# A change to a kernel

A Trainium2 kernel in raw Bass. Each change is traced through the code before it is run; then its result is given, and at the end why.

## The inputs

From the reference program:

~~~python
kernel_name = 'mk_sandwich_d2_jaxref_r4_773f9b'
~~~

The reference program's inputs, by name, type and shape:

~~~text
L0_attn_hidden_states: float32 [4, 512, 512]
L0_attn_in_proj_w: float32 [1024, 512]
L0_attn_gate_proj_w: float32 [1024, 512]
L0_attn_out_proj_w: float32 [512, 1024]
L0_attn_conv_weight: float32 [1024, 4]
L0_attn_conv_bias: float32 [1024]
L0_attn_dt_w: float32 [16, 64]
L0_attn_dt_b: float32 [16]
L0_attn_A_log: float32 [16, 64]
L0_attn_B: float32 [16, 64]
L0_attn_C: float32 [16, 64]
L0_attn_D: float32 [16, 64]
L0_ffn_gate_weight: float32 [8, 512]
L0_ffn_gate_up_weights: float32 [8, 704, 512]
L0_ffn_down_weights: float32 [8, 512, 352]
L0_ffn_shared_gate_up: float32 [1408, 512]
L0_ffn_shared_down: float32 [512, 704]
L1_attn_Wq: float32 [512, 2048]
L1_attn_Wk: float32 [512, 2048]
L1_attn_Wv: float32 [512, 2048]
L1_attn_Wa: float32 [512, 16]
L1_attn_ba: float32 [16]
L1_attn_Wb: float32 [512, 16]
L1_attn_bb: float32 [16]
L1_attn_Wg: float32 [512, 2048]
L1_attn_Wo: float32 [2048, 512]
L1_attn_qcw: float32 [2048, 4]
L1_attn_qcb: float32 [2048]
L1_attn_kcw: float32 [2048, 4]
L1_attn_kcb: float32 [2048]
L1_attn_vcw: float32 [2048, 4]
L1_attn_vcb: float32 [2048]
L1_attn_ln_w: float32 [128]
L1_attn_ln_b: float32 [128]
L1_ffn_switch_w: float32 [8, 262144]
L1_ffn_switch_b: float32 [8]
L1_ffn_w1: float32 [8, 32, 32]
L1_ffn_b1: float32 [8, 32]
L1_ffn_w2: float32 [8, 32, 32]
L1_ffn_b2: float32 [8, 32]
L1_ffn_w3: float32 [512, 512]
L1_ffn_b3: float32 [512]
~~~

## The kernel

This version passes the check below. Parts that the changes do not touch are left out, as marked.

~~~python
from contextlib import ExitStack
import concourse.bass as bass
from concourse import mybir
from concourse.alu_op_type import AluOpType as ALU
ACT = mybir.ActivationFunctionType
AX = mybir.AxisListType
F32 = mybir.dt.float32
U32 = mybir.dt.uint32
I32 = mybir.dt.int32
P = 128
DM = 512
KD = DM // P
NB = 4
SEQ = 512
TPB = SEQ // P
NT = NB * TPB
# ... lines 17 to 19 left out
TAPS = 4
# ... lines 21 to 26 left out
NH = 16
DH = 128
HG = 4
NG = NH // HG
# ... lines 31 to 40 left out
class Program:
    def __init__(self, nc, io):
        self.nc, self.io = nc, io
# ... lines 44 to 46 left out
    def sem(self, name):
        self.phase_sems.append(self.nc.alloc_semaphore(name=name))
        return self.phase_sems[-1]
    def swdge_sem(self, name):
        return self.lasting.enter_context(self.nc.semaphore(name))
# ... lines 52 to 59 left out
    def sb(self, stack, name, shape, dt=F32):
        return stack.enter_context(self.nc.sbuf_tensor(name, shape, dt))
    def ps(self, stack, name, shape, dt=F32):
        return stack.enter_context(self.nc.psum_tensor(name, shape, dt))
# ... lines 64 to 69 left out
    c["ident"] = pr.sb(stack, "ident", [P, P])
# ... lines 71 to 89 left out
def phase_ssm(pr, con, XT, s_gu0):
    nc, io = pr.nc, pr.io
# ... lines 92 to 95 left out
    with ExitStack() as st:
        sb = lambda n, s: pr.sb(st, "a_" + n, s)
        ps = lambda n, s: pr.ps(st, "a_ps_" + n, s)
        sem = lambda n: pr.sem("a_" + n)
# ... lines 100 to 109 left out
        soft = sb("soft", [P, 2, SEQ])
# ... lines 111 to 129 left out
        pj_ready, gt_ready, dt_ready, yo_ready = sem("pj_ready"), sem("gt_ready"), sem("dt_ready"), sem("yo_ready")
        tap_done = sem("tap_done")
        conv_step = sem("conv_step")
        gt_free = sem("gt_free")
        silu_done = sem("silu_done")
        soft_step = sem("soft_step")
# ... lines 136 to 308 left out
        def _(e):
# ... lines 310 to 318 left out
            def first(m):
# ... lines 320 to 323 left out
                e.activation(conv[:, c % 2, :], pj[c % 2][:, :], ACT.Identity, bias=conv_b[:, c:c + 1],
                             scale=conv_w[:, c, TAPS - 1:TAPS]).then_inc(tap_done, 1)
# ... lines 326 to 329 left out
            def silu(m):
                c = m % CT
                e.wait_ge(conv_step, (m + 1) * T1)
                if m >= CT:
                    e.wait_ge(drive_done, m - CT + 1)
                    e.wait_ge(skip_done, m - CT + 1)
                e.activation(xc[:, c, :], conv[:, c % 2, :], ACT.Silu).then_inc(silu_done, 1)
# ... lines 337 to 424 left out
        def _(e):
# ... lines 426 to 469 left out
            def taps(m):
                c = m % CT
                e.wait_ge(tap_done, m + 1)
                for s in range(1, TAPS):
                    if s > 1:
                        e.wait_ge(conv_step, m * T1 + s - 1)
                    o = conv[:, c % 2, s:SEQ]
                    e.scalar_tensor_tensor(o, pj[c % 2][:, 0:SEQ - s], conv_w[:, c, TAPS - 1 - s:TAPS - s], o,
                                           ALU.mult, ALU.add).then_inc(conv_step, 1)
# ... lines 479 to 617 left out
        sb = lambda n, s, dt: pr.sb(stack, "route_" + n, s, dt)
# ... lines 619 to 639 left out
def phase_moe_shared(pr, con, XT, w_gu, gu_loaded, rt, s_gu0, rows_in, kept):
    nc, io = pr.nc, pr.io
    NF = NSH * len(FT)
    with ExitStack() as st:
        sb = lambda n, s, dt=F32: pr.sb(st, "b_" + n, s, dt)
        ps = lambda n, s: pr.ps(st, "b_ps_" + n, s)
        sem = lambda n: pr.sem("b_" + n)
# ... lines 647 to 669 left out
        logits, earlier, in_tile = as_tiles(y_ps[0]), as_tiles(y_ps[1]), as_tiles(y_ps[2])
# ... lines 671 to 687 left out
        silu_done = sem("silu_done")
# ... lines 689 to 745 left out
        def _(e):
# ... lines 747 to 754 left out
                for dst, mask in ((earlier, "before"), (in_tile, "ones")):
# ... lines 756 to 774 left out
            def downs(b):
# ... lines 776 to 911 left out
def phase_moe_experts(pr, con, w_gu, gu_loaded, rt, rows_in, kept):
    nc, io = pr.nc, pr.io
    NF = len(FT)
    with ExitStack() as st:
        sb = lambda n, s, dt=F32: pr.sb(st, "x_" + n, s, dt)
        ps = lambda n, s: pr.ps(st, "x_ps_" + n, s)
        sem = lambda n: pr.sem("x_" + n)
# ... lines 919 to 932 left out
        silu_done = sem("silu_done")
# ... lines 934 to 1042 left out
class DeltaInput:
    def __init__(self, pr, stack):
        sb = lambda n, s: pr.sb(stack, "c_" + n, s)
        self.w = {m: sb("w_" + m, [P, KD, HG * DH]) for m in "gkqv"}
        self.conv_t = [sb(f"conv_t{i}", [P, 3, HG, TAPS + 1]) for i in range(2)]
        self.heads = {m: sb(f"{m}T0", [P, HG, SEQ]) for m in "kq"}
        self.heads["v"] = sb("vT", [P, HG, SEQ])
        self.xs0 = sb("xs0", [P, KD, SEQ])
# ... lines 1051 to 1054 left out
    def slot_out(n):
        return "kqv"[n % 3] if n < 11 else "kq"[(n + 1) % 2]
    def heads_out(self, n):
        return self.heads[self.slot_out(n)][:, :, :].rearrange("p h (c m) -> p (h c) m", m=P)
    def kept_out(self, n):
        return self.conv[:, n, :] if n < 4 else self.w["g"][:, n - 4, :]
def phase_moe_out(pr, con, XT, rt, tab, first, kept):
    nc, io = pr.nc, pr.io
    T1 = TAPS - 1
    UNITS = 3 * HG
    PJ = 3
    STAGES = 4
    with ExitStack() as st:
        sb = lambda n, s, dt=F32: pr.sb(st, "o_" + n, s, dt)
        sem = lambda n: pr.sem("o_" + n)
# ... lines 1070 to 1076 stand in the diff
        y_rs, x_rs = sb("y_rs", [P, TPB]), sb("x_rs", [P, TPB])
        y_nb, x_nb = sb("y_nb", [P, TPB]), sb("x_nb", [P, TPB])
        w_ab, bias = sb("w_ab", [P, KD, 2 * NH]), sb("bias", [P, 2 * NH])
        z, soft = sb("z", [P, NT, 2 * NH]), sb("soft", [P, NT, 2 * NH])
# ... lines 1081 to 1086 stand in the diff
        cum_ps = [cum_pairs[i][:, k, :] for i in range(2) for k in range(2)]
        pj = [pr.ps(st, f"o_ps_pj{i}", [P, SEQ]) for i in range(PJ)]
        shared_loaded, x_loaded = [sem(f"shared_loaded{i}") for i in range(2)], [sem(f"x_loaded{i}") for i in range(2)]
        w_loaded = {m: sem(f"w_{m}_loaded") for m in "kqv"}
        taps_loaded, ab_loaded = sem("taps_loaded"), sem("ab_loaded")
        picked_loaded = [[pr.swdge_sem(f"o_picked_loaded{i}{c}") for c in range(TPB)] for i in range(2)]
        half_sum, y_done = sem("half_sum"), sem("y_done")
# ... lines 1094 to 1097 left out
        x_stored, xt_stored = sem("x_stored"), sem("xt_stored")
        z_ready, z_done, soft_step = sem("z_ready"), sem("z_done"), sem("soft_step")
# ... lines 1100 to 1105 stand in the diff
        dest = lambda u: first.heads["kqv"[u // HG]][:, u % HG, :]
        @block.sync
        def _(e):
# ... lines 1109 to 1112 left out
            e.dma_start(w_ab[:, :, :], io["w_ab"]).then_inc(ab_loaded, 16)
            e.dma_start(bias[:, :], io["b_ab"].partition_broadcast(P)).then_inc(ab_loaded, 16)
            e.dma_start(first.conv_t[0][:, :, :, :], io["conv_t"][0]).then_inc(taps_loaded, 16)
            e.dma_start(first.w["k"][:, :, :], io["w_k"][0]).then_inc(w_loaded["k"], 16)
            load(1)
            for m in "qv":
                e.dma_start(first.w[m][:, :, :], io["w_" + m][0]).then_inc(w_loaded[m], 16)
            for b in range(NB):
# ... lines 1121 to 1123 left out
                e.dma_start(io["xt_d"][b], XT[:, b, :, :]).then_inc(xt_stored, 16)
                if b + 2 < NB:
                    e.wait_ge(y_done, TPB * (b + 1))
                    e.wait_ge(x_stored, 16 * (b + 1))
# ... lines 1128 to 1138 stand in the diff
        def _(e):
            for b in range(NB):
                if b >= 2:
                    e.wait_ge(y_done, TPB * (b - 1))
                for c in range(TPB):
                    for k in range(2):
                        n = b * TPB + c
# ... lines 1146 to 1151 stand in the diff
                b, c = downs[i]
                if i >= PJ:
# ... lines 1154 to 1159 left out
                mm.then_inc(down_ready, 1)
            def turn(b):
                for c in range(TPB):
# ... lines 1163 to 1166 left out
                    for k in range(KD):
                        mm = e.transpose(turned[c % 2][:, k, :], xn[:, c, k * P:(k + 1) * P], con["ident"][:, :])
                    mm.then_inc(turn_ready, 1)
# ... lines 1170 to 1175 stand in the diff
                                      start=(k == 0), stop=(k == KD - 1))
                mm.then_inc(z_ready, 1)
            def unit(u):
                m, h = "kqv"[u // HG], u % HG
                if h == 0:
                    e.wait_ge(w_loaded[m], 16)
                if u == 0:
                    e.wait_ge(xt_done, TPB)
                if u >= PJ:
                    e.wait_ge(conv_step, T1 * (u - PJ + 1))
                elif u == 0:
                    e.wait_ge(down_copied, len(downs))
                for k in range(KD):
                    mm = e.matmul(pj[u % PJ][:, :], first.w[m][:, k, h * DH:(h + 1) * DH], XT[:, 0, k, :],
                                  start=(k == 0), stop=(k == KD - 1))
                mm.then_inc(pj_ready, 1)
            for i in range(len(downs) - 1):
                down(i)
            for b in range(NB):
                if b > 0:
# ... lines 1196 to 1201 stand in the diff
                if b == 0:
                    unit(0)
# ... lines 1204 to 1216 stand in the diff
            mm.then_inc(rows_ready, 1)
        @block.scalar
        def _(e):
            def scale(b, src, dst, mv_ready, mv, ln, rs, nb, ln_done, rstd, offset, normed):
                e.wait_ge(mv_ready, TPB * (b + 1))
                e.activation(ln[:, :], mv[:, :, 1], ACT.Ln, bias=con["eps"][:, :]).then_inc(ln_done, 1)
                e.wait_ge(ln_done, b + 1)
                e.activation(rs[:, :], ln[:, :], ACT.Exp, scale=-0.5).then_inc(rstd, 1)
                e.wait_ge(rstd, b + 1)
                e.wait_ge(offset, b + 1)
                for c in range(TPB):
                    e.activation(dst[:, c, :], src[:, c, :], ACT.Identity, bias=nb[:, c:c + 1], scale=rs[:, c:c + 1]).then_inc(normed, 1)
# ... lines 1229 to 1236 left out
            def take_turned(b):
                for c in range(TPB):
                    e.wait_ge(turn_ready, b * TPB + c + 1)
                    e.activation(XT[:, b, :, c * P:(c + 1) * P], turned[c % 2][:, :, :], ACT.Copy).then_inc(xt_done, 1)
            def tap(u):
                m, h = u // HG, u % HG
                if u == 0:
                    e.wait_ge(taps_loaded, 16)
                e.wait_ge(pj_ready, u + 1)
                e.activation(dest(u), pj[u % PJ][:, :], ACT.Identity, bias=first.conv_t[0][:, m, h, TAPS:TAPS + 1],
                             scale=first.conv_t[0][:, m, h, TAPS - 1:TAPS]).then_inc(tap_done, 1)
            def silu(u):
                e.wait_ge(conv_step, T1 * (u + 1))
                e.activation(dest(u), dest(u), ACT.Silu).then_inc(silu_done, 1)
            def take_down(i):
                b, c = downs[i]
                e.wait_ge(down_ready, i + 1)
                if i >= STAGES:
                    e.wait_ge(down_stored[i % STAGES], 16 * (i // STAGES))
# ... lines 1256 to 1261 stand in the diff
            scale_y(0)
# ... lines 1263 to 1267 left out
            for b in range(1, NB):
                if b > 1:
                    tap(3 * b - 3)
                scale_y(b)
                tap(3 * b - 3 if b == 1 else 3 * b - 2)
                scale_x(b)
                if b == 1:
                    tap(1)
# ... lines 1276 to 1293 stand in the diff
            for i, name in enumerate(("decay_before", "decay_upto", "decay_all")):
                e.wait_ge(cum_ready, 2 if i == 0 else 4)
# ... lines 1296 to 1305 stand in the diff
                for c in range(TPB):
# ... lines 1307 to 1311 left out
            def offset(b, mv, rs, nb, rstd, done):
                e.wait_ge(rstd, b + 1)
                e.scalar_tensor_tensor(nb[:, :], mv[:, :, 0], -1.0, rs[:, :], ALU.mult, ALU.mult).then_inc(done, 1)
            def sums(b):
# ... lines 1316 to 1320 left out
                for c in range(TPB):
                    e.wait_ge(picked_loaded[i][c], 32 * (b // 2 + 1))
                    e.scalar_tensor_tensor(y[:, c, :], picked[i][0][:, c, :], weight(0, c), shared[i][:, c, :], ALU.mult, ALU.add).then_inc(half_sum, 1)
                    e.wait_ge(half_sum, TPB * b + c + 1)
                    e.scalar_tensor_tensor(y[:, c, :], picked[i][1][:, c, :], weight(1, c), y[:, c, :], ALU.mult, ALU.add).then_inc(y_done, 1)
                means(b, y, lambda c: e.wait_ge(y_done, TPB * b + c + 1), y_stats, y_st, y_means, y_mv)
# ... lines 1327 to 1333 left out
            def taps(u):
                m, h = u // HG, u % HG
                e.wait_ge(tap_done, u + 1)
                for s in range(1, TAPS):
                    if s > 1:
                        e.wait_ge(conv_step, T1 * u + s - 1)
                    o = dest(u)[:, s:SEQ]
                    e.scalar_tensor_tensor(o, pj[u % PJ][:, 0:SEQ - s], first.conv_t[0][:, m, h, TAPS - 1 - s:TAPS - s], o,
                                           ALU.mult, ALU.add).then_inc(conv_step, 1)
            x_shift = lambda b: offset(b, x_mv, x_rs, x_nb, x_rstd, x_offset)
            e.tensor_scalar(from_middle[:, :], con["upto"][:, :], con["upto"][:, P // 2 - 1:P // 2], None, ALU.subtract).then_inc(middle_made, 1)
            sums(0)
            residual(0)
# ... lines 1347 to 1352 stand in the diff
                    taps(3 * b - 3)
                residual(b)
# ... lines 1355 to 1367 stand in the diff
            e.wait_ge(soft_step, 3)
            for i, table in enumerate((log_decay, log_beta)):
# ... lines 1370 to 1380 stand in the diff
        gu_loaded = pr.sem("b_gu_loaded")
        rows_in = ExpertRows(pr, weights)
# ... lines 1383 to 1390 stand in the diff
    H4 = [P, HG, P]
    NR = NG * NB
    TAP_STEPS = TAPS - 1
    KEY_SCALE = DH ** -0.5
    CONVS = 3 * HG
    NL = len(LEVELS)
    NM = TPB * HG
    SUB_STEPS = 1 + 1 + 2 * (BB - 1) - 3
    BH = BB // 2
    RSTD_STEPS = 3
    PAIRS = TPB // 2
    HB = P // 2
    with ExitStack() as st:
        sb = lambda n, s: pr.sb(st, "c_" + n, s)
        ps = lambda n, s: pr.ps(st, "c_ps_" + n, s)
        sem = lambda n: pr.sem("c_" + n)
# ... lines 1407 to 1420 stand in the diff
        kd = sb("kd", [P, TPB - 1, HG, DH])
        S = sb("S", [P, HG, DH])
# ... lines 1423 to 1436 left out
        kk_ps, kq_ps, d_ps, z_ps, r_ps, t_ps = (ps(k, [P, SEQ]) for k in ("kk", "kq", "d", "z", "r", "t"))
# ... lines 1438 to 1446 left out
        upper_half, lower_half = slice(0, HB), slice(HB, P)
        bank_of = [[pj[(s + u + (u > HG + 1)) % 2] for u in range(CONVS)] for s in range(2)]
# ... lines 1449 to 1451 left out
        on_heads = lambda a, c: a[:, c, :].unsqueeze(2).to_broadcast(H4)
        of_round = io["cum_d"].rearrange("(r q) m -> r (q m)", r=NR)
        over_heads = lambda m: m[:, :].unsqueeze(1).to_broadcast(H4)
# ... lines 1455 to 1457 left out
        xs_loaded = [sem(f"xs_loaded{i}") for i in range(2)]
        ct_loaded = [sem(f"ct_loaded{i}") for i in range(2)]
        masks_made, cleared, halves_made = sem("masks_made"), sem("cleared"), sem("halves_made")
        before_scaled = sem("before_scaled")
# ... lines 1462 to 1468 stand in the diff
        corner_cut = sem("corner_cut")
# ... lines 1470 to 1487 left out
        wo_loaded, ahead_loaded = [sem(f"wo_loaded{g}") for g in range(NG)], [sem(f"ahead_loaded{n}") for n in range(AHEAD + 2)]
# ... lines 1489 to 1496 left out
        after_first = lambda r: r > 0
        @block.sync
        def _(e):
            e.dma_start(ln_w[:, :], io["ln_w"].partition_broadcast(P)).then_inc(ln_loaded, 16)
            e.dma_start(ln_b[:, :], io["ln_b"].partition_broadcast(P)).then_inc(ln_loaded, 16)
            def load_w(m, hg):
                e.dma_start(w[m][:, :, :], io["w_" + m][hg]).then_inc(w_loaded[m], 16)
            def w_here(m, hg):
                e.wait_ge(w_loaded[m], 16 * hg + 16)
                e.sem_inc(w_ready[m], NB)
            def load_round(q):
                e.dma_start(xs[q % 2][:, :, :], io["xt_d"][q % NB]).then_inc(xs_loaded[q % 2], 16)
# ... lines 1509 to 1520 stand in the diff
            for r in range(NR):
                hg = r // NB
                before_next = r % NB == NB - 2 and hg + 1 < NG
                if r + 1 < NR:
                    e.wait_ge(A_done, TPB * (r + 1))
                    e.wait_ge(kd_done, (TPB - 1) * (r + 1))
                    load_cum(r + 1)
                if before_next:
                    e.wait_ge(pj_ready, CONVS * (r + 1) + HG)
                    load_w("k", hg + 1)
                    w_here("k", hg + 1)
                if r + 2 < NR:
                    e.wait_ge(gp_ready, TPB * r + TPB)
                    e.wait_ge(conv_step, TAP_STEPS * (CONVS * (r + 1) + 2))
                    load_round(r + 2)
# ... lines 1536 to 1538 left out
                if before_next:
                    for i, m in ((1, "q"), (2, "v")):
                        e.wait_ge(pj_ready, CONVS * (r + 1) + HG * (i + 1))
# ... lines 1542 to 1551 left out
            for g in range(1, NG):
                e.wait_ge(pj_ready, CONVS * (NR - 1) + HG * g)
                if g < NG - 1:
# ... lines 1555 to 1558 left out
            load_w_o(NG - 1)
# ... lines 1560 to 1566 left out
            for n in (AHEAD, AHEAD + 1):
                e.wait_ge(ahead_loaded[n], 16)
# ... lines 1569 to 1575 stand in the diff
                for c in range(TPB):
                    e.tensor_tensor(G[:, c], G[:, c], over_heads(not_yet), ALU.add).then_inc(cum_masked, 1)
                for c in range(TPB):
                    e.wait_ge(cum_masked, TPB * r + c + 1)
                    e.tensor_tensor(G[:, c], G[:, c], on_heads(gain[r], c), ALU.add).then_inc(G_biased, 1)
# ... lines 1581 to 1584 left out
            def gate_out(q, buf, c):
# ... lines 1586 to 1589 left out
                for i, (b, op) in enumerate(((over_heads(ln_w), ALU.mult), (over_heads(ln_b), ALU.add), (gates[buf][:, c], ALU.mult))):
# ... lines 1591 to 1603 left out
            def set_up():
# ... lines 1605 to 1614 left out
                    e.affine_select(out=one_of[i], in_=one_of[i], compare_op=ALU.not_equal, fill=1.0, base=-i,
                                    pattern=[[1, BB], [-2, BH]], channel_multiplier=0).then_inc(masks_made, 1)
# ... lines 1617 to 1629 stand in the diff
        @block.tensor
        def _(e):
            def unit(q, xb, u, halves_=(0, 1), xs_at=None, ks=None):
                for half in halves_:
                    if half == 0:
                        if u == 0:
                            e.wait_ge(xs_loaded[xb], xs_at)
                        if u % HG == 0:
                            e.wait_ge(w_ready["kqv"[u // HG]], q + 1)
                        if u == HG - 1:
                            e.wait_ge(kd_done, (TPB - 1) * q)
                        elif u == HG:
                            e.wait_ge(g_copied, TPB * q)
                        elif u == HG + 1:
                            e.wait_ge(A_done, TPB * q)
                        elif u == HG + 2:
                            e.wait_ge(g_copied, TPB * q - 1)
                        elif u == HG + 3:
                            e.wait_ge(conv_step, TAP_STEPS * (CONVS * q + u))
                        else:
                            e.wait_ge(conv_step, TAP_STEPS * (CONVS * q + u + 1))
                    for k in ks or range(half * KD // 2, (half + 1) * KD // 2):
                        mm = e.matmul(bank_of[xb][u][:, :], w["kqv"[u // HG]][:, k, (u % HG) * DH:(u % HG + 1) * DH], xs[xb][:, k, :],
                                      start=(k == 0), stop=(k == KD - 1))
                mm.then_inc(pj_ready, 1) if k == KD - 1 else None
# ... lines 1655 to 1695 left out
            def a_round(r, buf, half, last=False):
# ... lines 1697 to 1706 left out
                e.wait_ge(silu_done, CONVS * r + 2 * HG + 4)
                for c in range(TPB):
# ... lines 1709 to 1717 left out
                    if c == TPB - 1:
                        next_unit(2)
                        if last:
                            out_part(0, range(NH - HG, NH))
                        gate_piece(r, buf, 0, last)
                    if c < TPB - 1:
                        if c > 0:
                            e.wait_ge(kd_done, r * (TPB - 1) + c)
                        for h in range(HG):
                            mm = e.transpose(r4[:, h, :], chunk(kT, h, c), con["ident"][:, :])
# ... lines 1728 to 1730 left out
                        else:
# ... lines 1732 to 1737 stand in the diff
                        e.wait_ge(v_done, n)
                    for h in range(HG):
                        mm = e.transpose(t4[:, h, :], chunk(vT, h, c), con["ident"][:, :])
# ... lines 1741 to 1745 left out
                def z_blocks():
                    e.wait_ge(T_done, 2 * (r + 1))
                    e.wait_ge(g_copied, TPB * r + 2)
                    if after_first(r):
# ... lines 1750 to 1873 left out
        def _(e):
# ... lines 1875 to 1877 left out
            def tap(q, buf, u, ct_at):
                m, h = u // HG, u % HG
                if u == 0:
                    e.wait_ge(ct_loaded[buf], ct_at)
                e.wait_ge(pj_ready, CONVS * q + u + 1)
                e.wait_ge(silu_done, CONVS * q + u + 1)
                e.activation(conv[:, u % 4, :], bank_of[buf][u][:, :], ACT.Identity, bias=conv_t[buf][:, m, h, TAPS:TAPS + 1],
                             scale=conv_t[buf][:, m, h, TAPS - 1:TAPS]).then_inc(tap_done, 1)
            def silu(q, buf, u):
                e.wait_ge(conv_step, TAP_STEPS * (CONVS * q + u + 3))
                e.activation(heads[buf]["kqv"[u // HG]][:, u % HG, :], conv[:, u % 4, :], ACT.Silu).then_inc(silu_done, 1)
# ... lines 1889 to 1894 left out
            def norm_root(q):
                step = q * RSTD_STEPS
# ... lines 1897 to 1900 left out
            def norm_apply(q, c):
                if c == 0:
                    e.wait_ge(o_rstd, (q + 1) * RSTD_STEPS)
                for h in range(HG):
                    i = c * HG + h
                    e.activation(o[:, c, h, :], o[:, c, h, :], ACT.Identity, bias=o_nb[:, i:i + 1],
                                 scale=o_rs[:, i:i + 1]).then_inc(o_normed, 1)
# ... lines 1908 to 1911 left out
            def a_round(r, buf, half, last=False):
# ... lines 1913 to 1918 left out
                def gains(c):
                    e.wait_ge(G_biased, r * TPB + c + 1)
                    e.activation(G[:, c], G[:, c], ACT.Exp).then_inc(G_done, 1)
                gains(0)
                for c in range(TPB):
# ... lines 1924 to 1927 left out
                    if not after_first(n):
                        e.wait_ge(cleared, 1)
                    for q in range(TPB):
                        on_q = slice(32 * q, 32 * q + 32)
                        e.activation(corners[on_q, c, :, :], negL[on_q, c, :, on_q], ACT.Copy).then_inc(corner_cut, 1)
                    if c != 1:
                        next_tap(max(c - 1, 0))
                    if c == 1 and after_first(r):
                        norm_root(r - 1)
# ... lines 1937 to 1942 stand in the diff
                for c in range(TPB - 1):
# ... lines 1944 to 1946 left out
                    e.activation(negv[:, c], t4, ACT.Copy, scale=-1.0).then_inc(v_done, 1)
                    if after_first(r):
# ... lines 1949 to 1951 left out
                e.activation(negv[:, TPB - 1], t4, ACT.Copy, scale=-1.0).then_inc(v_done, 1)
                if after_first(r):
                    norm_apply(r - 1, TPB - 1)
                next_tap(HG)
                def spread(dst, src, q, done):
                    on_q = slice(32 * q, 32 * q + 32)
                    e.activation(dst[on_q, :, :, on_q].rearrange("p c h m -> p (c h) m"),
                                 src[on_q].rearrange("p c h m -> p (c h) m"), ACT.Copy).then_inc(done, 1)
# ... lines 1960 to 1987 left out
                for c in range(TPB):
                    n = r * TPB + c
                    e.wait_ge(err_ready, n + 1)
                    e.activation(err[:, :, :], z4, ACT.Copy, scale=-1.0).then_inc(err_done, 1)
# ... lines 1992 to 2001 left out
                next_silu(CONVS - 2)
                next_tap(CONVS - 1)
            def tail(r, buf):
                a_round(r, buf, None, last=True)
                e.preload_act_table_set("natural_log_exp_and_others")
# ... lines 2007 to 2014 left out
            e.wait_ge(ot_stored, 16 * NR * TPB + 16)
# ... lines 2016 to 2022 stand in the diff
                e.tensor_scalar(lower[:, :], upper[:, :], -1.0, 1.0, ALU.mult, ALU.add).then_inc(halves_made, 1)
# ... lines 2024 to 2029 left out
            def taps(q, buf, u, ct_at):
                m, h = u // HG, u % HG
                if u == 0:
                    e.wait_ge(ct_loaded[buf], ct_at)
                e.wait_ge(tap_done, CONVS * q + u + 1)
                for s in range(1, TAPS):
                    if s > 1:
                        e.wait_ge(conv_step, (CONVS * q + u + 2) * TAP_STEPS + s - 1)
                    oc = conv[:, u % 4, s:SEQ]
                    e.scalar_tensor_tensor(oc, bank_of[buf][u][:, 0:SEQ - s], conv_t[buf][:, m, h, TAPS - 1 - s:TAPS - s], oc,
                                           ALU.mult, ALU.add).then_inc(conv_step, 1)
            def diagonal_inverse(r, meanwhile):
                step = r * SUB_STEPS
# ... lines 2043 to 2045 left out
                e.transpose(block_L[:, :, :], mats(corners[:, :, :, :]).unsqueeze(2).to_broadcast([P, BB, 2, NM])).then_inc(sub_step, 1)
# ... lines 2047 to 2164 left out
def phase_out(pr, con, XT, given):
    nc, io = pr.nc, pr.io
# ... lines 2167 to 2169 left out
    with ExitStack() as st:
        sb = lambda n, s: pr.sb(st, "d_" + n, s)
        ps = lambda n, s: pr.ps(st, "d_ps_" + n, s)
        sem = lambda n: pr.sem("d_" + n)
# ... lines 2174 to 2205 left out
        z_ps = [yo[1], yo[0], o_ps[0], o_ps[1]]
        ring = [yo[0], yo[1], h_ps[0], h_ps[1], o_ps[0], o_ps[1]]
        bank = {n: ring[n - AHEAD] if n < AHEAD + 6 else yo[(n - AHEAD) % 2] for n in range(AHEAD, NT)}
        heads_loaded = {m: pr.swdge_sem(f"d_heads_{m}_loaded") for m in "kqv"}
# ... lines 2210 to 2224 left out
        z_ready, z_added, z_stats, z_means, z_step, z_normed, out_done = (sem("z_" + k) for k in ("ready", "added", "stats", "means", "step", "normed", "out_done"))
# ... lines 2226 to 2390 left out
        def _(e):
# ... lines 2392 to 2394 left out
            def scale(n, dst, src, means, mv, ln_done, ln, rstd, rs, offset, nb, normed):
# ... lines 2396 to 2606 left out
def program(nc, io):
    for name in ("x1", "x2", "x3", "xn", "y_shared"):
        io[name] = nc.dram_tensor(name, [NB, SEQ, DM], F32).ap()
# ... lines 2610 to 2615 stand in the diff
    with pr.lasting as lasting:
        con = constants(pr, lasting)
        XT = pr.sb(lasting, "XT", [P, NB, KD, SEQ])
        with ExitStack() as first:
            rt = Routing(pr, first)
# ... lines 2621 to 2627 left out
            given = DeltaInput(pr, first)
            with ExitStack() as tables:
                tab = gate_tables(pr, tables)
# ... lines 2631 to 2682 left out
    arrays, io = {}, {}
# ... lines 2684 to 2686 left out
        io[name] = nc.dram_tensor(f"in_{name}", a.shape, mybir.dt.from_np(a.dtype), kind="ExternalInput").ap()
# ... lines 2688 to 2691 left out
~~~

## The check

Each version is built for the chip and then run in the instruction-level simulator with its race detector on. The run must end, and the outputs must be finite and agree with the reference within bounds. A version can fail by a data race, a semaphore race, a deadlock, NaN or inf, wrong values, a read of memory that it has not written, or a refusal by the build. The simulator fills memory that was never written with NaN and refuses most reads of bytes that still belong to an earlier tile. The race detector takes semaphore waits and drains, with what follows from them, as order. Queue order serves between TensorE's matmuls and transposes, except in the row-tile case below; on another engine it does not order a compute instruction's write after an earlier compute instruction's read, whatever the distance. It also counts as data races, when nothing orders them, two engines on one PSUM bank and 32-partition quadrant, reads included; two matmuls from different row tiles of one tiling mode into one bank and quadrant; and two Pool instructions in which different Q7 cores both read or both write the same 16 partitions, the cores being counted from each operand's start partition. A wait on an engine's compute instruction covers its earlier compute instructions. Most reads of SBUF or PSUM bytes last written under another tensor's name are refused, padding included.

## Change 1, to the kernel above

~~~diff
--- before.py
+++ after.py
@@ -1070,7 +1070,8 @@
         x = [sb(f"x{i}", [P, TPB, DM]) for i in range(2)]
         y, yn, xn = sb("y", [P, TPB, DM]), sb("yn", [P, TPB, DM]), sb("xn", [P, TPB, DM])
         shared = [sb(f"shared{i}", [P, TPB, DM]) for i in range(2)]
-        picked = [[sb(f"picked{i}{k}", [P, TPB, DM]) for k in range(2)] for i in range(2)]
+        picked = [[tab["G"][:, :, :, :].rearrange("p c h m -> p c (h m)"), tab["xs1"]],
+                  [sb(f"picked1{k}", [P, TPB, DM]) for k in range(2)]]
         y_st, x_st = sb("y_st", [P, TPB, 6]), sb("x_st", [P, TPB, 6])
         y_mv, x_mv = sb("y_mv", [P, TPB, 2]), sb("x_mv", [P, TPB, 2])
         y_ln, x_ln = sb("y_ln", [P, TPB]), sb("x_ln", [P, TPB])
@@ -1081,6 +1082,7 @@
         log_decay, log_beta = sb("log_decay", [P, NG, NB, TPB, HG]), sb("log_beta", [P, NG, NB, TPB, HG])
         from_middle = sb("from_middle", [P, P])
         cum, cum_rows = (yn[:, i, 0:2 * P].rearrange("p (k m) -> p k m", m=P) for i in range(2))
+        cum0, row0 = soft[:, TPB, 0:TPB * HG], soft[0:TPB * HG, NT - TPB:, :].rearrange("q j m -> q (j m)")
         turned = [pr.ps(st, f"o_ps_tp{i}", [P, KD, P]) for i in range(2)]
         z_ps = pr.ps(st, "o_ps_z", [P, NT, 2 * NH])
         cum_pairs = [pr.ps(st, f"o_ps_cum{i}", [P, 2, NT * NH]) for i in range(2)]
@@ -1100,6 +1102,10 @@
         logs_done, cum_ready, tables_done = sem("logs_done"), sem("cum_ready"), sem("tables_done")
         middle_made, cum_copied, rows_ready, rows_copied, rows_stored = sem("middle_made"), sem("cum_copied"), sem("rows_ready"), sem("rows_copied"), sem("rows_stored")
         pj_ready, tap_done, conv_step, silu_done = sem("pj_ready"), sem("tap_done"), sem("conv_step"), sem("silu_done")
+        z0_done, soft0_step, logs0_done, gain0_done = sem("z0_done"), sem("soft0_step"), sem("logs0_done"), sem("gain0_done")
+        cum0_ready, cum0_copied, row0_ready, row0_copied, row0_stored = (sem(n) for n in ("cum0_ready", "cum0_copied", "row0_ready", "row0_copied", "row0_stored"))
+        G0_loaded, G0_masked, G0_biased, not_yet_made = sem("G0_loaded"), sem("G0_masked"), sem("G0_biased"), sem("not_yet_made")
+        delta_loaded = sem("delta_loaded")
         down_ready, down_copied, down_stored = sem("down_ready"), sem("down_copied"), [sem(f"down_stored{i}") for i in range(STAGES)]
         downs = [(b, c) for b in KEPT for c in range(TPB)]
         block = st.enter_context(nc.Block())
@@ -1128,11 +1134,27 @@
                     for stored in down_stored:
                         e.wait_ge(stored, 16 * (b + 1))
                     load(b + 2)
+                if b == 0:
+                    e.dma_start(first.conv_t[1][:, :, :, :], io["conv_t"][0]).then_inc(delta_loaded, 16)
+                if b == 1:
+                    e.wait_ge(down_ready, len(downs))
+                    e.dma_start(first.w["g"][:, :, :], io["w_g"][0]).then_inc(delta_loaded, 16)
+                    e.wait_ge(xt_stored, 16 * 2)
+                    e.dma_start(first.xs0[:, :, :], io["xt_d"][0]).then_inc(delta_loaded, 16)
+                if b == 2:
+                    e.wait_ge(row0_copied, 1)
+                    e.dma_start(io["cum0_d"], row0).then_inc(row0_stored, 16)
+                    e.wait_ge(y_done, TPB * 3)
+                    e.wait_ge(row0_stored, 16)
+                    e.dma_start(tab["G"][:, :, :, :].rearrange("p c h m -> p (c h m)"),
+                                io["cum0_d"].rearrange("q m -> (q m)").partition_broadcast(P)).then_inc(G0_loaded, 16)
+                    e.dma_start(tab["xs1"][:, :, :], io["xt_d"][1]).then_inc(delta_loaded, 16)
             e.wait_ge(rows_copied, 1)
             e.dma_start(io["cum_d"].rearrange("(i p) m -> p i m", p=P), cum_rows[:, :, :]).then_inc(rows_stored, 16)
             e.wait_ge(x_stored, 16 * NB)
             e.wait_ge(xt_stored, 16 * NB)
             e.wait_ge(rows_stored, 16)
+            e.wait_ge(delta_loaded, 16 * 4)
             for stored in down_stored:
                 e.wait_ge(stored, 16 * len(downs) // STAGES)
         @block.gpsimd
@@ -1146,6 +1168,15 @@
                         e.indirect_dma_start(picked[b % 2][k][:, c, :], None, io["y_slots"].rearrange("t p d -> (t p) d"),
                                              bass.IndirectOffsetOnAxis(rt.slot[:, k, n:n + 1], 0)).then_inc(picked_loaded[b % 2][c], 16)
             pr.clear_retired(e)
+            e.tensor_scalar(tab["not_yet"][:, :], con["upto"][:, :], -1.0, 1e30, ALU.add, ALU.mult).then_inc(not_yet_made, 1)
+            e.wait_ge(not_yet_made, 1)
+            e.wait_ge(G0_loaded, 16)
+            e.wait_ge(gain0_done, 1)
+            G = tab["G"]
+            for c in range(TPB):
+                e.tensor_tensor(G[:, c], G[:, c], tab["not_yet"][:, :].unsqueeze(1).to_broadcast([P, HG, P]), ALU.add).then_inc(G0_masked, 1)
+                e.wait_ge(G0_masked, c + 1)
+                e.tensor_tensor(G[:, c], G[:, c], tab["gain"][:, 0, 0, c, :].unsqueeze(2).to_broadcast([P, HG, P]), ALU.add).then_inc(G0_biased, 1)
         @block.tensor
         def _(e):
             def down(i):
@@ -1170,6 +1201,8 @@
             def gate_logits(b):
                 e.wait_ge(ab_loaded, 32)
                 e.wait_ge(xt_done, TPB * (b + 1))
+                if b == 1:
+                    e.wait_ge(z0_done, 1)
                 for c in range(TPB):
                     for k in range(KD):
                         mm = e.matmul(z_ps[:, b * TPB + c, :], XT[:, b, k, c * P:(c + 1) * P], w_ab[:, k, :],
@@ -1196,6 +1229,11 @@
                     unit(3 * b)
                 if b == NB - 1:
                     unit(3 * b + 1)
+                if b == 2:
+                    e.wait_ge(middle_made, 1)
+                    e.wait_ge(logs0_done, 2)
+                    e.matmul(cum_ps[0][:, 0:TPB * HG], from_middle[:, :], log_decay[:, 0, 0, :, :].rearrange("p c h -> p (c h)"),
+                             start=True, stop=True).then_inc(cum0_ready, 1)
                 turn(b)
                 if b == 0:
                     down(len(downs) - 1)
@@ -1204,13 +1242,16 @@
                 if b < NB - 1:
                     unit(3 * b + 1)
                     unit(3 * b + 2)
+                if b == 2:
+                    e.wait_ge(cum0_copied, 1)
+                    e.transpose(cum_ps[2][0:TPB * HG, 0:P], cum0, con["ident"][:, :]).then_inc(row0_ready, 1)
                 gate_logits(b)
-            e.wait_ge(middle_made, 1)
+            unit(UNITS - 1)
+            e.wait_ge(row0_copied, 1)
             e.wait_ge(logs_done, NG)
             for dst, mask in zip(cum_ps, (from_middle, con["before"], con["upto"], con["ones"])):
                 e.matmul(dst, mask[:, :], log_decay[:, :, :, :, :].rearrange("p g b c h -> p (g b c h)"),
                          start=True, stop=True).then_inc(cum_ready, 1)
-            unit(UNITS - 1)
             e.wait_ge(cum_copied, 1)
             for i in range(2):
                 mm = e.transpose(turned[0][:, i, :], cum[:, i, :], con["ident"][:, :])
@@ -1256,6 +1297,13 @@
                 e.activation(first.conv[:, i % STAGES, :], pj[i % PJ][:, :], ACT.Copy).then_inc(down_copied, 1)
                 e.wait_ge(down_copied, i + 1)
                 e.dma_start(rows(io["y_shared"], b)[:, c, :], first.conv[:, i % STAGES, :]).then_inc(down_stored[i % STAGES], 16)
+            def soft_plus(of, done, step):
+                e.wait_ge(done, 1)
+                e.activation(soft[:, of, :], z[:, of, :], ACT.Abs).then_inc(step, 1)
+                e.wait_ge(step, 1)
+                e.activation(soft[:, of, :], soft[:, of, :], ACT.Exp, scale=-1.0).then_inc(step, 1)
+                e.wait_ge(step, 2)
+                e.activation(soft[:, of, :], soft[:, of, :], ACT.Ln, bias=1.0).then_inc(step, 1)
             e.preload_act_table_set("natural_log_exp_and_others")
             for i in range(5):
                 take_down(i)
@@ -1276,18 +1324,23 @@
                 tap(3 * b - 1)
                 if b == NB - 1:
                     tap(UNITS - 3)
+                if b == 2:
+                    e.wait_ge(cum0_ready, 1)
+                    e.activation(cum0, cum_ps[0][:, 0:TPB * HG], ACT.Copy).then_inc(cum0_copied, 1)
                 take_turned(b)
+                if b == 1:
+                    soft_plus(slice(0, TPB), z0_done, soft0_step)
+                if b == 2:
+                    e.wait_ge(row0_ready, 1)
+                    e.activation(row0, cum_ps[2][0:TPB * HG, 0:P], ACT.Copy).then_inc(row0_copied, 1)
             tap(UNITS - 2)
             e.preload_act_table_set("silu_and_others")
-            for u in range(2 * HG - 1):
+            for u in range(2 * HG):
                 silu(u)
-            e.wait_ge(z_done, 1)
             e.preload_act_table_set("natural_log_exp_and_others")
-            e.activation(soft[:, :, :], z[:, :, :], ACT.Abs).then_inc(soft_step, 1)
-            e.wait_ge(soft_step, 1)
-            e.activation(soft[:, :, :], soft[:, :, :], ACT.Exp, scale=-1.0).then_inc(soft_step, 1)
-            e.wait_ge(soft_step, 2)
-            e.activation(soft[:, :, :], soft[:, :, :], ACT.Ln, bias=1.0).then_inc(soft_step, 1)
+            e.wait_ge(row0_stored, 16)
+            soft_plus(slice(0, NT), z_done, soft_step)
+            tap(UNITS - 1)
             flat = lambda a: a[:, :, :, :, :].rearrange("p g b c h -> p (g b c h)")
             e.wait_ge(cum_ready, 2)
             e.activation(cum.rearrange("p i m -> p (i m)"), cum_ps[0], ACT.Copy).then_inc(cum_copied, 1)
@@ -1296,10 +1349,6 @@
                 e.activation(flat(tab[name]), cum_ps[i + 1], ACT.Exp).then_inc(tables_done, 1)
             e.wait_ge(rows_ready, 1)
             e.activation(cum_rows[:, :, :], turned[0][:, 0:2, :], ACT.Copy).then_inc(rows_copied, 1)
-            tap(UNITS - 1)
-            e.preload_act_table_set("silu_and_others")
-            for u in range(2 * HG - 1, UNITS):
-                silu(u)
         @block.vector
         def _(e):
             def means(b, src, ready, stats, st_, mv_ready, mv):
@@ -1347,6 +1396,12 @@
             x_shift(0)
             for b in range(1, NB):
                 sums(b)
+                if b == 2:
+                    e.wait_ge(soft0_step, 3)
+                    for i, table in enumerate((log_decay, log_beta)):
+                        of_heads = slice(NH * i, NH * i + HG)
+                        e.scalar_tensor_tensor(table[:, 0, 0, :, :], z[:, 0:TPB, of_heads], 0.0, soft[:, 0:TPB, of_heads],
+                                               ALU.min, ALU.subtract).then_inc(logs0_done, 1)
                 if b == 1:
                     e.wait_ge(taps_loaded, 16)
                 else:
@@ -1355,13 +1410,19 @@
                 taps(3 * b - 3 if b == 1 else 3 * b - 2)
                 x_shift(b)
                 if b == 1:
+                    e.wait_ge(ab_loaded, 32)
+                    e.wait_ge(z_ready, 1)
+                    e.tensor_tensor(z[:, 0:TPB, :], z_ps[:, 0:TPB, :], bias[:, :].unsqueeze(1).to_broadcast([P, TPB, 2 * NH]), ALU.add).then_inc(z0_done, 1)
                     taps(1)
                 taps(3 * b - 1)
+                if b == 2:
+                    e.wait_ge(cum0_copied, 1)
+                    e.tensor_tensor(tab["gain"][:, 0, 0, :, :].rearrange("p c h -> p (c h)"),
+                                    log_beta[:, 0, 0, :, :].rearrange("p c h -> p (c h)"), cum0, ALU.subtract).then_inc(gain0_done, 1)
             taps(UNITS - 3)
             taps(UNITS - 2)
             of_group = lambda a, g, of: a[:, :, of + g * HG:of + (g + 1) * HG]
             as_rows = lambda t, g: t[:, g].rearrange("p b c h -> p (b c) h")
-            e.wait_ge(ab_loaded, 32)
             e.wait_ge(z_ready, NB)
             e.tensor_tensor(z[:, :, :], z_ps[:, :, :], bias[:, :].unsqueeze(1).to_broadcast([P, NT, 2 * NH]), ALU.add).then_inc(z_done, 1)
             e.wait_ge(z_done, 1)
@@ -1370,11 +1431,12 @@
                 for g in range(NG):
                     e.scalar_tensor_tensor(as_rows(table, g), of_group(z, g, NH * i), 0.0, of_group(soft, g, NH * i),
                                            ALU.min, ALU.subtract).then_inc(logs_done, 1)
+            taps(UNITS - 1)
             e.wait_ge(logs_done, 2 * NG)
             e.wait_ge(cum_copied, 1)
+            e.wait_ge(G0_biased, TPB)
             flat = lambda a: a[:, :, :, :, :].rearrange("p g b c h -> p (g b c h)")
             e.tensor_tensor(flat(tab["gain"]), flat(log_beta), cum.rearrange("p i m -> p (i m)"), ALU.subtract).then_inc(tables_done, 1)
-            taps(UNITS - 1)
 def phase_moe(pr, con, XT, rt, s_gu0, kept):
     with ExitStack() as weights:
         w_gu = pr.sb(weights, "b_w_gu", [P, NE, KD, 2 * FE])
@@ -1383,8 +1445,12 @@
         phase_moe_shared(pr, con, XT, w_gu, gu_loaded, rt, s_gu0, rows_in, kept)
         phase_moe_experts(pr, con, w_gu, gu_loaded, rt, rows_in, kept)
 def gate_tables(pr, stack):
-    return {k: pr.sb(stack, k + "_all", [P, NG, NB, TPB, HG]) for k in
-            ("gain", "decay_before", "decay_upto", "decay_all")}
+    tab = {k: pr.sb(stack, k + "_all", [P, NG, NB, TPB, HG]) for k in
+           ("gain", "decay_before", "decay_upto", "decay_all")}
+    tab["not_yet"] = pr.sb(stack, "c_not_yet", [P, P])
+    tab["G"] = pr.sb(stack, "c_G", [P, TPB, HG, P])
+    tab["xs1"] = pr.sb(stack, "c_xs1", [P, KD, SEQ])
+    return tab
 def phase_delta(pr, con, XT, tab, given):
     nc, io = pr.nc, pr.io
     HC = HG * DH
@@ -1407,14 +1473,13 @@
         w, conv_t = given.w, given.conv_t
         in_XT = [XT[:, b, :, :].rearrange("p c (h m) -> p c h m", h=HG) for b in range(NB)]
         ln_w, ln_b = sb("ln_w", [P, DH]), sb("ln_b", [P, DH])
-        xs = [given.xs0, sb("xs1", [P, KD, SEQ])]
+        xs = [given.xs0, tab["xs1"]]
         heads = [given.heads, {m: sb(f"{m}T1", [P, HG, SEQ]) for m in "kq"}]
         heads[1]["v"] = given.heads["v"]
         gates = [sb(f"gate{i}", [P, TPB, HG, DH]) for i in range(2)]
         conv = given.conv
         gain, before, upto, whole = ([tab[k][:, r // NB, r % NB] for r in range(NR)] for k in ("gain", "decay_before", "decay_upto", "decay_all"))
-        not_yet = sb("not_yet", [P, P])
-        G = sb("G", [P, TPB, HG, P])
+        not_yet, G = tab["not_yet"], tab["G"]
         negL = sb("negL", [P, TPB, HG, P])
         A, Z, negv, o = in_XT
         R, T = sb("R", [P, TPB, HG, P]), sb("T", [P, TPB, HG, P])
@@ -1462,7 +1527,8 @@
         pj_ready, gp_ready = sem("pj_ready"), sem("gp_ready")
         tap_done = sem("tap_done")
         conv_step = sem("conv_step")
-        silu_done = sem("silu_done")
+        silu_done, v_first_done = sem("silu_done"), sem("v_first_done")
+        vT_first = given.heads["v"]
         g_copied, g_done = sem("g_copied"), sem("g_done")
         cum_loaded, cum_masked, G_biased, G_done = sem("cum_loaded"), sem("cum_masked"), sem("G_biased"), sem("G_done")
         kk_ready, L_done, A_done = sem("kk_ready"), sem("L_done"), sem("A_done")
@@ -1509,12 +1575,11 @@
                 e.dma_start(conv_t[q % 2][:, :, :, :], io["conv_t"][q // NB]).then_inc(ct_loaded[q % 2], 16)
             def load_cum(r):
                 e.dma_start(G[:, :, :, :].rearrange("p c h m -> p (c h m)"), of_round[r].partition_broadcast(P)).then_inc(cum_loaded, 16)
-            load_cum(0)
-            load_round(1)
-            load_w("g", 0)
-            e.dma_start(xs[0][:, :, :], io["xt_d"][0]).then_inc(xs_loaded[0], 16)
-            e.sem_inc(ct_loaded[0], 16)
-            for m in "kqv":
+            e.sem_inc(cum_loaded, 16)
+            for i in range(2):
+                e.sem_inc(xs_loaded[i], 16)
+                e.sem_inc(ct_loaded[i], 16)
+            for m in "kqvg":
                 e.sem_inc(w_loaded[m], 16)
             for m in "kqvg":
                 w_here(m, 0)
@@ -1569,7 +1634,7 @@
         @block.gpsimd
         def _(e):
             for s, k in ((conv_step, (CONVS + 2) * TAP_STEPS), (silu_done, CONVS + 4), (ot_done, 2), (ot_stored, 16),
-                         (pj_ready, CONVS), (tap_done, CONVS)):
+                         (pj_ready, CONVS), (tap_done, CONVS), (cum_masked, TPB), (G_biased, TPB)):
                 e.sem_inc(s, k)
             def bias_gains(r):
                 e.wait_ge(cum_loaded, 16 * (r + 1))
@@ -1617,13 +1682,11 @@
                 made += 3
                 e.wait_ge(masks_made, made)
                 e.memset(R[:, :, :, :], 0.0).then_inc(cleared, 1)
-                e.wait_ge(cleared, 3)
+                e.wait_ge(cleared, 2)
             e.memset(negL[:, :, :, 0:1], 0.0).then_inc(cleared, 1)
-            e.tensor_scalar(not_yet[:, :], con["upto"][:, :], -1.0, 1e30, ALU.add, ALU.mult).then_inc(cleared, 1)
             all_before = tab["decay_before"][:, :, :, :, :].rearrange("p g b c h -> p (g b c h)")
             e.tensor_scalar(all_before, all_before, KEY_SCALE, None, ALU.mult).then_inc(before_scaled, 1)
-            e.wait_ge(cleared, 2)
-            bias_gains(0)
+            e.wait_ge(cleared, 1)
             set_up()
             rounds(e, lambda r, buf, half: a_round(r, buf), tail)
             pr.clear_retired(e)
@@ -1732,6 +1795,8 @@
                             next_unit(1, (c - 1,))
                 gate_piece(r, buf, 1, last)
                 e.wait_ge(silu_done, CONVS * r + CONVS + 4)
+                if not after_first(r):
+                    e.wait_ge(v_first_done, HG)
                 for c in range(TPB):
                     n = r * TPB + c
                     if c > 0:
@@ -1937,6 +2002,9 @@
                 e.preload_act_table_set("silu_and_others")
                 if after_first(r):
                     silu(r, buf, CONVS - 1)
+                else:
+                    for h in range(HG):
+                        e.activation(vT_first[:, h, :], vT_first[:, h, :], ACT.Silu).then_inc(v_first_done, 1)
                 if last:
                     keep(0)
                 gate(r, buf, 0)
@@ -2016,7 +2084,7 @@
         @block.vector
         def _(e):
             def set_up():
-                e.wait_ge(cleared, 3)
+                e.wait_ge(cleared, 2)
                 e.wait_ge(before_scaled, 1)
                 e.tensor_reduce(upper[:, :], upper_of[:, :], AX.X, ALU.add).then_inc(halves_made, 1)
                 e.wait_ge(halves_made, 1)
@@ -2610,6 +2678,7 @@
     io["xt_d"] = nc.dram_tensor("xt_d", [NB, P, KD, SEQ], F32).ap()
     io["slot_token"] = nc.dram_tensor("slot_token", [NS * P, 1], U32).ap()
     io["y_slots"] = nc.dram_tensor("y_slots", [NS, P, DM], F32).ap()
+    io["cum0_d"] = nc.dram_tensor("cum0_d", [TPB * HG, P], F32).ap()
     io["cum_d"] = nc.dram_tensor("cum_d", [2 * P, P], F32).ap()
     io["ot_d"] = nc.dram_tensor("ot_d", [NG, NB, TPB, P, HG, P], F32).ap()
     pr = Program(nc, io)
~~~

### Trace

1. Hunks in order.
 - `picked[0]` becomes views of `tab["G"]` and `tab["xs1"]`. `cum0` and `row0` are views of `soft`. Fourteen semaphores are added.
 - Sync loads `conv_t[1]`, `w["g"]`, `xs0` and `xs1`, stores `row0` and loads G by broadcast.
 - Pool builds `not_yet` and the first round's biased G.
 - TensorE gates `gate_logits(1)`, adds a `cum0` matmul and a transpose in `cum_ps[0]` and `cum_ps[2]`, and issues `unit(11)` earlier.
 - ScalarE gains `soft_plus`, the copies and one more `silu`; the v silus leave this phase.
 - VectorE gains z0, logs0 and gain0, and `taps(11)` moves.
 - `gate_tables` grows. The delta phase replaces loads with `sem_inc`, counts `cleared` to 2 and adds `v_first_done`.
 - `cum0_d` is a new [16,128] DRAM tensor.

2. Shapes. G is [P,4,4,128], so its view is [P,4,512]; xs1 is [P,4,512]. Both match `picked[i][k][:, c, :]`. `cum0` is `soft[:,4,0:16]`. `row0` is `soft[0:16,12:16,:]`, merged to [16,128] because j steps 32. The softplus of batch 0 uses `soft[:,0:4,:]`, which is disjoint from both. The transpose takes [128,16] to [16,128]. Row q = c*HG+h of `cum0_d` is the order in which `of_round[0]` reads `cum_d`, so G gets the same values as before.

3. Does refilling G and xs1 overtake the gathers' readers? `picked[0]` serves b=0 and b=2. Sync at b=2 waits `y_done, TPB * 3` = 12. The twelfth increment is on the second sum of b=2, c=3, and that wait also covers the earlier half sums. The half sums waited on `picked_loaded`, so the gathers have landed too. The b=3 gathers write only `picked[1]`. The G load also waits `row0_stored, 16`. The xs1 load needs `xt_d[1]`, and sync waited `xt_stored` 32 at b=1, when only two stores had been issued. Both refills are ordered.

4. Does `w["g"]` get overwritten while kept rows are read? `kept_out` uses it for n≥4, in later phases. Sync waits `down_ready, len(downs)`, and the last down is issued by TensorE at b=0. That increment follows every down matmul. `conv_t[1]` and `xs0` have no printed user in this phase. `delta_loaded` gets four DMAs, 64, and 16*4 is waited.

5. PSUM. `z_ps` is 16*32*4 = 2048 bytes, one bank, so VectorE reading batch 0 could meet gate matmuls of batch 1. TensorE waits `z0_done` when b is 1, and VectorE waits `z_ready, 1`, which gate_logits(0) gives. For `cum_ps[0]`, the matmul's result is copied after `cum0_ready`. The transpose goes to the other pair's bank after `cum0_copied`. The final four matmuls wait `row0_copied`, a ScalarE increment later than `cum0_copied`. No two engines share a bank at once.

6. Progress. Units run 0,1,2 | 3,4,5 | 6,7,8 | 9,10 | 11.
 - At b=1, VectorE does taps(0), x_shift(1), z0, then taps(1), taps(2). z0 needs only gate_logits(0). ScalarE runs the softplus after take_turned(1), and turn(1) needs unit(3), hence only taps(0).
 - At b=2, VectorE waits `soft0_step` 3, then does logs0 and taps(3). TensorE's unit(6) needs conv_step 12, which is taps(3). The `cum0` matmul then has `logs0_done` 2.
 - ScalarE reaches the cum0 copy after tap(5), whose unit(5) is already issued. VectorE's gain0 follows taps(5). unit(7) and unit(8) need taps(4) and taps(5), and the row transpose comes after them. ScalarE's `row0_ready` wait comes after take_turned(2), so turn(2) does not depend on it.
 - At the end gate_logits(3) precedes unit(11), which needs taps(8). ScalarE's silu(7) needs taps(7), run at b=3. z_done follows taps(10), soft_plus follows that, then tap(11). VectorE does the logs and then taps(11), and TensorE needs only `logs_done` 4 and `row0_copied`. No cycle appears.

7. Same-engine hazards on VectorE. Queue order does not order a write after a read there.
 - logs0 reads `z[:,0:4]`; the final add rewrites z. VectorE waits `cum0_copied` in between, which comes from `cum0_ready`, for which TensorE waited `logs0_done, 2`. This also covers the matmul's read of `log_decay`.
 - ScalarE's Abs of z is covered by `soft0_step` 3.
 - gain0 reads `log_beta`, later rewritten by the full logs. VectorE's own `e.wait_ge(z_done, 1)` is on a later VectorE instruction, so it covers gain0.
 - The final `gain` write waits `G0_biased, TPB`, so Pool's read has ended.

8. Does the full softplus overwrite live `cum0` or `row0`? ScalarE waits `row0_stored, 16` for the DMA's read. Inside soft_plus, `z_done` covers gain0's read of cum0 and the logs0 reads of soft. The transpose's read is behind `row0_ready`, which ScalarE waited. ScalarE's own earlier writes are closed by those same chains.

9. Pool. `not_yet_made` is waited before use, G by `G0_loaded`, gain by `gain0_done`. Each biasing waits `G0_masked, c + 1`. Operands start at partition 0 in SBUF, so every core stays on its own 16 partitions. `gain0_done` comes before VectorE's `G0_biased` wait, so there is no loop.

10. Delta counts. `cum_loaded` starts at 16, while `cum_masked` and `G_biased` start at 4. bias_gains(1) then waits 32 and 5, as when round 0 ran there. load_cum(1) is held by `A_done` 4, after the round-0 gains. `xs_loaded` and `ct_loaded` start at 16 and `w_loaded["g"]` at 16. `cleared` now has two increments, negL then R; Pool's and VectorE's waits are 2 and ScalarE's wait of 1 still means negL. Whether a left-out line waits for 3 is not shown.

11. v heads. Units 8 to 11 leave the out phase after their taps without Silu. In round 0 ScalarE applies Silu to four heads under `silu_and_others`, where later rounds run silu(11). TensorE waits `v_first_done, HG` before `chunk(vT, h, c)`, beside its `silu_done` wait, so it blocks at a point where later rounds already depend on that place. The next v writes in the printed tail, `next_silu(CONVS - 2)`, come after the negv copies of the transposes. k and q, units 0 to 7, are done by `range(2 * HG)`.

12. Space. `tab` grows by 16,896 bytes per partition, while the out phase drops 16,384 and delta drops 16,896. The out total grows by 512. Whether the MoE phases run with `tab` open, and the semaphore total after fifteen more, stand in left-out lines; neither total can be formed.

13. Weighing. No printed access lacks its order, and the values repeat the replaced path. The riskiest new access is the broadcast into G over gather buffers, closed by `e.wait_ge(y_done, TPB * 3)`; next is the reuse of `soft`, closed by `row0_stored` and `z_done`. What remains is unseen space, semaphore budget or a left-out wait. The forecast is a pass.

Verdict before the run: it passes the check (chance of passing: 77 in 100).

### Result

The version passed the check. It also gave the right result on a Trainium2 chip.

## Why change 1 passed

A near version failed with a data race:

~~~text
PsumBankConflict: PSUM bank conflict (core 0): PE WRITE(o_ps_z) and the earlier DVE READ(o_ps_z) both use PSUM bank 2, partitions 0-31, and nothing orders them: the earlier instruction is DVE instruction #829 and engine PE is only synchronized with DVE instructions through #828.
Prior Instruction I-5462 : DVE TensorTensor wait:S[o_z_ready]>=1 out=[dt.float32@o_z_set:[[512, 128], [1, 128]]] in=[dt.float32@o_ps_z_set:[[512, 128], [1, 128]], dt.float32@o_bias_set:[[32, 128], [0, 4], [1, 32]]] op=AluOpType.add  update:S[o_z0_done]++1
[cut]
~~~

From that version to this one:

~~~diff
--- before.py
+++ after.py
@@ -1202,4 +1202,6 @@
                 e.wait_ge(ab_loaded, 32)
                 e.wait_ge(xt_done, TPB * (b + 1))
+                if b == 1:
+                    e.wait_ge(z0_done, 1)
                 for c in range(TPB):
                     for k in range(KD):
@@ -1409,10 +1411,9 @@
                 x_shift(b)
                 if b == 1:
-                    taps(1)
-                taps(3 * b - 1)
-                if b == 1:
                     e.wait_ge(ab_loaded, 32)
                     e.wait_ge(z_ready, 1)
                     e.tensor_tensor(z[:, 0:TPB, :], z_ps[:, 0:TPB, :], bias[:, :].unsqueeze(1).to_broadcast([P, TPB, 2 * NH]), ALU.add).then_inc(z0_done, 1)
+                    taps(1)
+                taps(3 * b - 1)
                 if b == 2:
                     e.wait_ge(cum0_copied, 1)
~~~

One place that could break was `z_ps`. By its printed shape it takes 16*32*4 = 2048 bytes per partition, one whole PSUM bank, and VectorE now reads batch 0 of it early while TensorE goes on to write batches 1 to 3. Different columns do not help: the check counts two engines on one bank and quadrant, and the Trainium skill's page "PSUM — Partial Sum Buffer" says such accesses collide even at disjoint columns and must be guarded by semaphore.

The near version shows the case. Its message names `PE WRITE(o_ps_z)` against the earlier `DVE READ(o_ps_z)`, instruction #829, the TensorTensor that updates `o_z0_done`; PE was synchronized only through #828. There the add stood after `taps(3 * b - 1)`. `unit(5)` waits `conv_step` 9, the end of taps(2), which likely is #828, so nothing TensorE waited for covered the add.

Two things differ. `e.wait_ge(z0_done, 1)` in `gate_logits` for b = 1 orders the matmuls after the read directly. The add also moved before `taps(1)`: `unit(4)` waits `conv_step` 6, the end of taps(1), and a wait on an engine's compute instruction covers its earlier compute instructions, so by the check's rule the move alone would order it too (not run).

The trace in hindsight. The forecast was right. Step 5 decided it: it found `z_ps` to be one bank and closed it with the `z0_done` wait. It did not see that `unit(4)`'s `conv_step` wait gives the same order a second time.

Step 10 has one slip: Pool's waits on `cleared` are not all 2, since `e.wait_ge(cleared, 1)` before `set_up()` waits for negL. Recounted: 14 new semaphores in the out phase and one in delta; `unit(6)` needs `conv_step` 12; `unit(11)` needs taps(8); `tab` grows by 16,896 bytes and the out phase by 512.

Steps 10 and 12 left doubts in unseen lines: another wait on `cleared`, the space and semaphore totals. The pass settles these for the build and the run. Step 11's order of later v writes rests on printed lines only. Step 13 ranked G and `soft` as riskier than `z_ps`, the one place where a near version is shown failing.

To carry over. When a change reads part of a PSUM bank early while TensorE keeps filling other columns of it, check that the next matmul into that bank waits on that very read, on a later compute instruction of the reading engine, or on something that follows from one of these, since a wait on the instruction just before it leaves the read uncovered.
